# A change to a kernel

A Trainium2 kernel in raw Bass. Each change is traced through the code before it is run; then its result is given, and at the end why.

## The inputs

The reference program's inputs, by name, type and shape:

~~~text
x: float32 [3125, 128]
src: int32 [100000]
dst: int32 [100000]
edge_weight: float32 [100000]
edge_weight1: float32 [100000, 1]
L0_gnn_W1: float32 [128, 128]
L0_gnn_W2: float32 [128, 128]
L0_gnn_w_ih: float32 [384, 256]
L0_gnn_w_hh: float32 [384, 128]
L0_gnn_b_ih: float32 [384]
L0_gnn_b_hh: float32 [384]
L1_gnn_alpha_logits: float32 [4]
L2_gnn_Wq_w: float32 [128, 256]
L2_gnn_Wq_b: float32 [256]
L2_gnn_Wk_w: float32 [128, 256]
L2_gnn_Wk_b: float32 [256]
L2_gnn_Wo_w: float32 [1280, 128]
L2_gnn_Wo_b: float32 [128]
L3_gnn_msg_w1: float32 [257, 128]
L3_gnn_msg_b1: float32 [128]
L3_gnn_msg_w2: float32 [128, 128]
L3_gnn_msg_b2: float32 [128]
L3_gnn_upd_w1: float32 [256, 128]
L3_gnn_upd_b1: float32 [128]
L3_gnn_upd_w2: float32 [128, 128]
L3_gnn_upd_b2: float32 [128]
~~~

## The kernel

This version passes the check below. Parts that the changes do not touch are left out, as marked.

~~~python
import concourse.bass as bass
from concourse import mybir
from contextlib import ExitStack
F32 = mybir.dt.float32
F16 = mybir.dt.float16
BF16 = mybir.dt.bfloat16
I32 = mybir.dt.int32
ALU = mybir.AluOpType
ACT = mybir.ActivationFunctionType
AX = mybir.AxisListType
N = 3125
E = 100000
D = 128
B = 125
NB = N // B
WPB = 10
WIN = (12, 13)
NW = NB * WPB
TE = 128
CT = 7
NT = CT * 128
PAD = 4000
FAR = 100000.0
RANGE_BITS = 10
RANGE = 1 << RANGE_BITS
KW = tuple(n * NB for n in WIN)
KEVEN = KW[1] + 1
SPANS = 128
BLOCKS_AT, COUNTS_AT = 2 * SPANS, 3 * SPANS
HEADS = 2
ORDER = 4
PANELS = 5
# ... lines 33 to 37 left out
CHUNKS = [(c, min(512, N - c)) for c in range(0, N, 512)]
GROUPS = [(g, min(4, NB - g)) for g in range(0, NB, 4)]
class Counter:
    def __init__(self, eng):
        self.eng = eng
# ... lines 43 to 49 left out
        self.eng, self.sem, self.n = eng, sem, 0
# ... lines 51 to 69 left out
    def sb(self, name, shape, dt=F32):
        return self.ctx.enter_context(self.nc.sbuf_tensor(f"{self.name}_{name}", shape, dt))
    def ps(self, name="ps"):
        return self.ctx.enter_context(self.nc.psum_tensor(f"{self.name}_{name}", [128, 8, 512], F32))
    def sem(self, name):
        sem = self.nc.alloc_semaphore(f"{self.name}_{name}")
        self.sems.append(sem)
        return sem
def bc(ap, n):
    return ap.unsqueeze(2).to_broadcast([ap.shape[0], ap.shape[1], n])
SPLIT = ((0, 112), (112, B))
LANDED = 16 * len(SPLIT)
def by_parts(eng, out, in_, sem):
    for p0, p1 in SPLIT:
        eng.dma_start(out[p0:p1], in_[p0:p1]).then_inc(sem, 16)
# ... lines 85 to 90 left out
class Ranges:
    def __init__(self, eng, g, slots):
        self.eng, self.g = eng, g
        regs = [[eng.alloc_register(name=f"range{slots}_{i}_{k}") for k in range(2)] for i in range(slots + 1)]
        self.regs, self.now = regs[:slots], regs[slots]
    def load(self, i, at):
        both = self.eng.value_load(self.g.bounds[0:1, bass.ds(at, 1)], min_val=0, max_val=NT * RANGE)
        for r, val in zip(self.regs[i], (both >> RANGE_BITS, both & (RANGE - 1))):
            self.eng.reg_mov(r, val)
    def range(self, i):
        for r, val in zip(self.now, self.regs[i]):
            self.eng.reg_mov(r, val)
        return [self.eng.snap(r, min_val=0, max_val=E // TE + 1) for r in self.now]
def setup_phase(nc, g, io):
    with Phase(nc, "setup") as ph:
# ... lines 106 to 114 left out
        ones = ph.sb("ones", [128, 128])
# ... lines 116 to 120 left out
        both = ph.sb("both", [128, 4])
        ps = ph.ps()
        s_pad = ph.sem("pad")
        s_in = ph.sem("in")
        s_x = ph.sem("x")
        s_const = ph.sem("const")
        s_f = ph.sem("f")
        s_tr = ph.sem("tr")
# ... lines 129 to 132 left out
        s_row = ph.sem("row")
        s_d = ph.sem("d")
        norm = Norm(ph, g.x, g.h)
        block = ph.ctx.enter_context(nc.Block())
        @block.scalar
        def _(a):
            norm.scalar(a)
        full = E // TE
        rows, tail = full - 128 * (CT - 1), E - full * TE
        @block.sync
        def _(sp):
            by_parts(sp, g.x, io["x"].rearrange("(b p) d -> p b d", p=B), s_x)
            sp.wait_ge(s_pad, 4)
            for r, a in zip(raw, (io["dst"], io["src"], io["w"], io["ea"])):
                sp.dma_start(r[:, 0:CT - 1, :],
                             a[0:128 * (CT - 1) * TE].rearrange("(c q p) -> q c p", q=128, p=TE)).then_inc(s_in, 16)
                sp.dma_start(r[0:rows, CT - 1, :],
                             a[128 * (CT - 1) * TE:full * TE].rearrange("(q p) -> q p", p=TE)).then_inc(s_in, 16)
                sp.dma_start(r[rows:rows + 1, CT - 1, 0:tail],
                             a[full * TE:E].rearrange("(q p) -> q p", q=1)).then_inc(s_in, 16)
        @block.gpsimd
        def _(pool):
# ... lines 155 to 157 left out
            pool.memset(g.ident[:], 0.0).then_inc(s_const, 1)
# ... lines 159 to 169 left out
                          allow_small_or_imprecise_dtypes=True).then_inc(s_const, 1)
            for q in range(2):
                pool.iota(g.win_base[:, q, :], [[-sum(KW), NW // 2]], base=-q * KW[0], channel_multiplier=0,
# ... lines 173 to 178 stand in the diff
        def _(pe):
            pe.wait_ge(s_const, 12)
            pe.wait_ge(s_in, 192)
            pe.wait_ge(s_f, 2)
            for i, a in enumerate((dst_q, src_q, raw[2], raw[3])):
                for c in range(CT):
                    last = pe.transpose(ps[:, 2 * i + c // 4, (c % 4) * 128:(c % 4) * 128 + 128], a[:, c, :], g.ident[:])
                last.then_inc(s_tr, 1)
# ... lines 187 to 196 left out
            last.then_inc(s_row, 1)
        @block.vector
        def _(v):
# ... lines 200 to 241 left out
            for k in range(3):
                lo, hi = lim[:, 2 * k:2 * k + 1], lim[:, 2 * k + 1:2 * k + 2]
# ... lines 244 to 249 left out
                if k < 2:
                    do(v.tensor_tensor(hi, hi, lo, ALU.subtract))
                    do(v.tensor_scalar(hi, hi, 1.0, None, ALU.max))
                else:
                    do(v.tensor_scalar(hi, hi, 1.0, 0.0, ALU.add, ALU.max))
                do(v.scalar_tensor_tensor(both[:, k:k + 1], lo, float(RANGE), hi, ALU.mult, ALU.add))
# ... lines 256 to 262 stand in the diff
    def __init__(self, ph, x, out):
        self.x, self.out = x, out
        self.xc = ph.sb("norm_xc", [B, NB, D])
# ... lines 266 to 271 left out
        self.s_done = [ph.sem(f"norm{i}") for i in range(2)]
    def wait(self, eng):
        for sem in self.s_done:
            eng.wait_ge(sem, 1)
    def vector(self, v):
# ... lines 277 to 280 left out
        v.tensor_scalar(m[:], m[:], -1.0 / D, None, ALU.mult).then_inc(self.s_mean, 1)
# ... lines 282 to 302 left out
        for b in range(self.SCALED):
            last = a.activation(self.out[:, b, 0:D], self.xc[:, b, :], ACT.Relu, scale=self.r[:, b:b + 1])
        last.then_inc(self.s_done[1], 1)
# ... lines 306 to 324 stand in the diff
            one(2, t + 1, n)
class Counts:
    def __init__(self, eng, g):
        self.eng, self.g = eng, g
# ... lines 329 to 342 stand in the diff
            one(1, n)
            one(2, n)
def build_phase(nc, g, dr, io, w):
    with Phase(nc, "build") as ph:
# ... lines 347 to 352 left out
        adj_t = [ph.sb(f"adj_t{i}", [B, N]) for i in range(2)]
        rowsum = ph.sb("rowsum", [B, NB, NB])
        ps = ph.ps()
# ... lines 356 to 360 left out
        s_weight = ph.sem("weight")
        s_high = ph.sem("high")
        s_low = ph.sem("low")
        s_tr = ph.sem("tr")
        s_moved = [ph.sem(f"moved{i}") for i in range(2)]
        s_n1 = ph.sem("n1")
        s_n1c = ph.sem("n1c")
        s_sum = ph.sem("sum")
        s_adjout = [ph.sem(f"adjout{i}") for i in range(2)]
        s_cntout = [ph.sem(f"cntout{i}") for i in range(2)]
        s_weights = ph.sem("weights")
# ... lines 372 to 378 stand in the diff
        def weight_bank(j):
            return j % 2
        def count_bank(j):
# ... lines 382 to 384 left out
        def in_block(tile, j):
            at = (j // 2) * sum(WIN) + (j % 2) * WIN[0]
            return tile[:, :, at:at + WIN[j % 2]]
        def before(d, j, parity):
# ... lines 389 to 396 stand in the diff
                block_of(pair * 2 + 1, 1, pair)
# ... lines 398 to 404 stand in the diff
        @block.vector
        def _(v):
            spans = Spans(v, g)
            def one(q, e):
                def tile(s, t, n):
                    at = bass.ds(t, 1)
                    v.wait_ge(s_free[s], n)
                    v.tensor_scalar(lanes[s][:], g.key_id[:, 0:128], g.lane[:, at], g.one_w3[:, at],
                                    ALU.is_equal, ALU.mult).then_inc(s_lanes[s], 1)
                    v.tensor_scalar(keys[s][:, 0:KW[q] + q], g.key_id[:, 0:KW[q] + q], g.key[:, at],
                                    g.win_base[:, q, bass.ds(e, 1)], ALU.subtract, ALU.is_equal).then_inc(s_keys[s], 1)
                return tile
            def low(w, j, parity):
                v.wait_ge(s_high, w + 1)
                v.tensor_tensor(in_block(cnt[parity][1], j), in_psum(count_bank(j), j), in_block(cnt[parity][0], j),
                                ALU.subtract).then_inc(s_low, 1)
            def row_sums(f, parity, i):
                at = slice(5 * i, 5 * i + 5)
                last = v.tensor_reduce(rowsum[:, bass.ds(f, 1), at].rearrange("p a k -> p (a k)"),
                                       adj[parity][0:B, at, :], AX.X, ALU.add)
                if i == 4:
                    last.then_inc(s_sum, 1)
# ... lines 427 to 451 stand in the diff
        @block.scalar
        def _(a):
            spans = Spans(a, g)
            def tile(s, t, n):
                a.wait_ge(s_lanes[s], n)
                a.wait_ge(s_free[s], n)
                a.activation(scaled[s][:], half(lanes[s], 1), ACT.Copy,
                             scale=g.w12[:, bass.ds(t, 1)]).then_inc(s_scaled[s], 1)
            def out_of_psum(w, j, parity, d, pair):
                a.wait_ge(s_opened, w + 2)
                if j == 0 and d is not None:
                    a.wait_ge(s_cntout[parity], (pair + 1 - parity) * (2 * LANDED) + 1)
                    a.wait_ge(s_n1, d)
                    a.wait_ge(s_sum, d)
                a.activation(in_block(cnt[parity][0], j), in_psum(count_bank(j), j), ACT.Copy,
                             accum_out=g.winsum[:, bass.ds(w, 1)]).then_inc(s_high, 1)
                a.activation(in_block(adj[parity], j), in_psum(weight_bank(j), j), ACT.Copy).then_inc(s_weight, 1)
            def n1_out(f):
                a.wait_ge(s_n1, f + 2)
                a.activation(g.n1[:, bass.ds(f, 1), :].rearrange("p a k -> p (a k)"), ps[0:B, N1, 0:D + 1],
                             ACT.Copy).then_inc(s_n1c, 1)
            def copy(out, in_):
# ... lines 474 to 496 stand in the diff
        def _(pe):
            counts = Counts(pe, g)
            def one(j):
                def tile(s, n):
                    first = s == 0
# ... lines 502 to 506 left out
                    pe.matmul(ps[:, weight_bank(j), 0:KW[j % 2]], half(lanes[s], 0), keys[s][:, 0:KW[j % 2]],
                              start=first, stop=False, skip_group_check=True)
                    pe.wait_ge(s_scaled[s], n)
                    for i in range(2):
                        last = pe.matmul(ps[:, weight_bank(j), 0:KW[j % 2]], half(scaled[s], i),
                                         keys[s][:, 0:KW[j % 2]], start=False, stop=False, skip_group_check=True)
# ... lines 513 to 523 stand in the diff
                                        g.ident[0:B, 0:B])
                last.then_inc(s_tr, 1)
            def neighbours(f, parity, j):
# ... lines 527 to 533 left out
            def finish(f, parity, j):
                if j == 1:
                    pe.wait_ge(s_weight, f * WPB + WPB)
                if 1 <= j <= NG:
                    transposed_group(f, parity, j - 1)
                if j >= 1:
                    neighbours(f, parity, j)
# ... lines 541 to 556 stand in the diff
            for part in range(2):
                pe.sem_inc(s_moved[part], 1)
            blocks(pe, block_of)
            pe.drain().then_inc(s_opened, 1)
            for j in range(1, WPB):
                finish(NB - 1, 0, j)
        @block.sync
        def _(sp):
            load_gate_weights(sp, io, w, s_weights)
            for i in range(2):
                sp.sem_inc(s_adjout[i], 1)
                sp.sem_inc(s_cntout[i], 1)
            def out_of(d, parity):
                sp.wait_ge(s_high, sp.snap(d * WPB + WPB))
                sp.wait_ge(s_low, sp.snap(d * WPB + WPB))
                sp.sem_inc(s_tick, 1)
# ... lines 573 to 583 left out
            for i in range(2):
                sp.wait_ge(s_cntout[i], (NB + 1 - i) // 2 * (2 * LANDED) + 1)
                sp.wait_ge(s_adjout[i], (NB + 1 - i) // 2 * LANDED + 1)
# ... lines 587 to 589 left out
def program(nc, io, out):
    ctx = ExitStack()
    Phase.used.clear()
    with ctx:
        def sb(name, shape, dt=F32):
            return ctx.enter_context(nc.sbuf_tensor(name, shape, dt))
        g, dr, w = Obj(), Obj(), Obj()
        dr.cnt = nc.dram_tensor("cnt_panels", (2, NB, B, N), BF16, kind="Internal").ap()
        dr.adj_t = nc.dram_tensor("adj_rows", (NB, B, N), F32, kind="Internal").ap()
        dr.table = nc.dram_tensor("src_table", (N, D), F32, kind="Internal").ap()
        g.x = sb("x", [B, NB, D])
        g.h = sb("h", [B, NB, D + 1])
        g.ident = sb("ident", [128, 128])
        g.dst = sb("dst", [128, NT])
# ... lines 604 to 610 stand in the diff
        g.deg = sb("deg", [B, NB])
        g.bias_rows = sb("bias_rows", [3, BIAS_MESSAGE + D], BF16)
        with ExitStack() as gates:
# ... lines 614 to 634 left out
def bias_rows(nc, g, io, w, ph):
    n = g.bias_rows.shape[1]
    left, part, kept = (ph.sb(name, [3, n]) for name in ("bias_left", "bias_part", "bias_kept"))
# ... lines 638 to 640 left out
    def run(pool):
        for at, name in ((BIAS_QK, "Wq_b"), (BIAS_QK + HEADS * D, "Wk_b"), (BIAS_MESSAGE, "mb1")):
# ... lines 643 to 649 left out
        for i in range(3):
# ... lines 651 to 654 left out
            do(pool.tensor_scalar(part[:], part[:], g.ident[0:3, i:i + 1], None, ALU.mult))
            do(pool.tensor_copy(kept[:], part[:]) if i == 0 else
               pool.tensor_tensor(kept[:], kept[:], part[:], ALU.add))
        do(pool.tensor_copy(g.bias_rows[:], kept[:]))
    return run
# ... lines 660 to 683 stand in the diff
        if beside:
# ... lines 685 to 772 stand in the diff
        last = pe.transpose(ps[:, bank, j * B:(j + 1) * B], in_(b), ident[0:B, 0:B])
    last.then_inc(sem, 1)
# ... lines 775 to 782 left out
def weights_phase(nc, g, io, w):
    with Phase(nc, "gruw") as ph:
        wih_t = ph.sb("wih_t", [128, 2, 3 * D])
        ps = ph.ps()
        s_tr = ph.sem("tr")
# ... lines 788 to 790 left out
        block = ph.ctx.enter_context(nc.Block())
# ... lines 792 to 831 left out
        def _(a):
            a.wait_ge(s_c, 4)
            a.activation(w.alpha[:], w.alpha[:], ACT.Exp).then_inc(s_c, 1)
def gru_phase(nc, g, w, n2):
    with Phase(nc, "gru") as ph:
# ... lines 837 to 839 left out
        ones = ph.sb("ones", [3, B], BF16)
        ps = ph.ps()
        s_one = ph.sem("one")
        s_tr = ph.sem("tr")
# ... lines 844 to 849 left out
        block = ph.ctx.enter_context(nc.Block())
# ... lines 851 to 854 left out
        def _(pe):
# ... lines 856 to 862 left out
            for b in range(NB):
                at = slice(b * B, (b + 1) * B)
# ... lines 865 to 874 left out
        def _(a):
            for k, (i, b0, n) in enumerate(jobs):
                if k % 2 == 0:
                    a.wait_ge(s_tr, k + 1)
                    a.activation(tr[i][:, b0 * B:(b0 + n) * B], ps[:, k % 8, 0:n * B], ACT.Copy).then_inc(s_c[0], 1)
            for b in range(NB):
                a.wait_ge(s_g, b + 1)
                a.activation(rz[:, b, :], ps[0:B, 2 * (b % 3), 0:2 * D], ACT.Sigmoid).then_inc(s_sig, 1)
            a.wait_ge(s_t, NB)
            a.activation(t[:], t[:], ACT.Tanh).then_inc(s_nn, 1)
# ... lines 885 to 909 left out
        ones = ph.sb("ones", [B, 1])
        onerow = ph.sb("onerow", [3, B], BF16)
        ksum = ph.sb("ksum", [D, HEADS])
        ps = ph.ps()
        s_in = ph.sem("in")
        s_one = ph.sem("one")
        s_wo = ph.sem("wo")
        s_tr = ph.sem("tr")
# ... lines 918 to 929 left out
        norm = Norm(ph, g.x, g.h)
        block = ph.ctx.enter_context(nc.Block())
# ... lines 932 to 934 left out
        def _(sp):
            for i, n in enumerate(("Wq", "Wk")):
                sp.dma_start(wqk[:, i, :], io[n + "_w"]).then_inc(s_in, 16)
            sp.dma_start(a2.wo[:], io["Wo_w"].rearrange("(t p) k -> p t k", p=D)).then_inc(s_wo, 16)
            sp.dma_start(a2.wob[:], io["Wo_b"].rearrange("(a k) -> a k", a=1).to_broadcast([B, D])).then_inc(s_wo, 16)
            sp.wait_ge(s_wo, 32)
# ... lines 941 to 1035 left out
def term_phase(nc, g, dr, a2, k, last_term, panels):
    with Phase(nc, f"term{k}") as ph:
        R = 2
        PER = 5
        CUTS = 0 if last_term else NB // PER
        W = HEADS * D
        NG = len(GROUPS)
# ... lines 1043 to 1048 left out
        row = ph.sb("row", [1, B])
        most = ph.sb("most", [1, 1])
        ps = ph.ps()
        s_most = ph.sem("most")
        s_flag = ph.sem("flag")
        s_tr = ph.sem("tr")
        s_tc = ph.sem("tc")
        s_y = ph.sem("y")
# ... lines 1057 to 1061 left out
        s_row = ph.sem("row")
        s_d = ph.sem("d")
        block = ph.ctx.enter_context(nc.Block())
# ... lines 1065 to 1068 left out
            def _(sp):
                for i in range(EARLY):
                    by_parts(sp, panels.buf[i][:], dr.cnt[0, i, :, :], panels.s_in[i])
# ... lines 1072 to 1119 left out
        def _(pool):
            if k == 0:
                pool.memset(a2.xp[:, :, 0, W:W + 1], 1.0)
# ... lines 1123 to 1170 left out
def count_phase(nc, g, dr, a2, k, panels):
    R = PANELS
    STEPS = NB // R
    W = HEADS * D
    lo = D if k == 0 else 0
# ... lines 1176 to 1178 left out
        ps = ph.ps()
        s_zero = ph.sem("zero")
        s_used = [ph.sem(f"used{i}") for i in range(R)]
        s_added = [ph.sem(f"added{i}") for i in range(R)]
        s_tick = ph.sem("tick")
        block = ph.ctx.enter_context(nc.Block())
        @block.gpsimd
        def _(pool):
            pool.memset(a2.t[:], 0.0).then_inc(s_zero, 1)
        @block.sync
        def _(sp):
            nparts = sp.value_load(a2.nparts[0:1, 0:1], min_val=1, max_val=2)
            for i in range(EARLY, R):
                by_parts(sp, panel[i][:], dr.cnt[0, i, :, :], s_in[i])
            rows = dr.cnt.rearrange("q a p n -> (q a) p n")
            with sp.Fori(1, nparts * STEPS) as step:
                for i in range(R):
                    sp.wait_ge(s_used[i], step)
                    sp.sem_inc(s_tick, 1)
                    by_parts(sp, panel[i][:], rows[bass.ds(step * R + i, 1), :, :]
                             .rearrange("a p n -> p (a n)"), s_in[i])
# ... lines 1200 to 1232 left out
def combine_phase(nc, g, a2, k):
    W = HEADS * D
    with Phase(nc, f"comb{k}") as ph:
# ... lines 1236 to 1238 left out
        ps = ph.ps()
        s_one = ph.sem("one")
        s_at = ph.sem("at")
        s_free = ph.sem("free")
        s_d = ph.sem("d")
        block = ph.ctx.enter_context(nc.Block())
        K = 8
        @block.tensor
        def _(pe):
            pe.wait_ge(s_one, 1)
            for b in range(NB):
                if b >= K:
                    pe.wait_ge(s_free, b - K + 1)
                pe.matmul(ps[0:B, b % K, 0:W], onerow[:], a2.vsum[:], start=True, stop=False, skip_group_check=True)
                for h in range(HEADS):
                    at = slice(h * D, (h + 1) * D)
                    last = pe.matmul(ps[0:B, b % K, at], a2.qs_t[:, h, b * B:(b + 1) * B], a2.kv[:, at], start=False,
                                     stop=True, skip_group_check=True)
                last.then_inc(s_at, 1)
        @block.vector
        def _(v):
# ... lines 1260 to 1270 left out
            for b in range(NB):
                v.wait_ge(s_at, b + 1)
                for h in range(HEADS):
                    at = slice(h * D, (h + 1) * D)
# ... lines 1275 to 1279 left out
def message_table_phase(nc, g, dr, io, a3):
    with Phase(nc, "table") as ph:
# ... lines 1282 to 1284 left out
        ps = ph.ps()
        s_in = ph.sem("in")
        s_one = ph.sem("one")
        s_tr = ph.sem("tr")
# ... lines 1289 to 1292 left out
        norm = Norm(ph, g.x, g.h)
        block = ph.ctx.enter_context(nc.Block())
        @block.sync
        def _(sp):
            sp.dma_start(w1[:], io["mw1"][0:2 * D, :].rearrange("(a p) k -> p a k", p=D)).then_inc(s_in, 16)
            sp.dma_start(a3.q_all[B:B + 1, :, :],
                         io["mw1"][2 * D:2 * D + 1, :].unsqueeze(1).to_broadcast([1, NB, D])).then_inc(s_in, 16)
            sp.wait_ge(s_pc[0], NB)
            by_parts(sp, dr.table.rearrange("(b p) d -> p b d", p=B), src[:], s_out)
            sp.wait_ge(s_out, LANDED)
            sp.wait_ge(s_in, 32)
        @block.tensor
        def _(pe):
# ... lines 1306 to 1312 left out
            for b in range(NB):
# ... lines 1314 to 1318 left out
                pe.matmul(ps[0:B, b % 8, D:2 * D], onerow[:], g.bias_rows[:, BIAS_MESSAGE:BIAS_MESSAGE + D],
                          start=False, stop=True,
                          skip_group_check=True).then_inc(s_p, 1)
        @block.scalar
        def _(a):
            norm.scalar(a)
            for k, (b0, n) in enumerate(GROUPS):
                if k % 2 == 0:
                    a.wait_ge(s_tr, k + 1)
                    a.activation(a3.h_t[:, b0 * B:(b0 + n) * B], ps[:, k, 0:n * B], ACT.Copy).then_inc(s_c[0], 1)
            for b in range(NB):
                a.wait_ge(s_p, b + 1)
                a.activation(src[:, b, :], ps[0:B, b % 8, 0:D], ACT.Copy).then_inc(s_pc[0], 1)
        @block.vector
        def _(v):
            v.memset(onerow[:], 1.0).then_inc(s_one, 1)
            norm.vector(v)
            for k, (b0, n) in enumerate(GROUPS):
                if k % 2 == 1:
                    v.wait_ge(s_tr, k + 1)
                    v.tensor_copy(a3.h_t[:, b0 * B:(b0 + n) * B], ps[:, k, 0:n * B]).then_inc(s_c[1], 1)
            for b in range(NB):
                v.wait_ge(s_pc[0], b + 1)
                v.tensor_copy(a3.q_all[0:B, b, :], ps[0:B, b % 8, D:2 * D]).then_inc(s_pc[1], 1)
def edge_phase(nc, g, dr, a3):
    S = 5
    with Phase(nc, "edge") as ph:
        idx = [ph.sb(f"idx{s}", [128, 1], I32) for s in range(S)]
        rows = [ph.sb(f"rows{s}", [128, D]) for s in range(S)]
# ... lines 1348 to 1351 left out
        ps = ph.ps()
        s_lane = ph.sem("lane")
        s_idx = [ph.sem(f"idx{s}") for s in range(S)]
        s_rows = [ph.sem(f"rows{s}") for s in range(S)]
        s_hot = [ph.sem(f"hot{s}") for s in range(S)]
        s_tr = [ph.sem(f"tr{s}") for s in range(S)]
# ... lines 1358 to 1360 left out
        s_sum = [ph.sem(f"sum{s}") for s in range(S)]
        s_out = ph.sem("out")
        s_tick = ph.sem("tick")
        block = ph.ctx.enter_context(nc.Block())
        SUMS = S
# ... lines 1366 to 1372 stand in the diff
        def _(pool):
            pool.iota(lane_id[:], [[1, B]], base=0, channel_multiplier=0,
# ... lines 1375 to 1381 stand in the diff
                    pool.wait_ge(s_idx[s], n)
                    pool.sem_inc(s_tick, 1)
                    pool.indirect_dma_start(rows[s][:], None, dr.table,
                                            bass.IndirectOffsetOnAxis(ap=idx[s][:], axis=0)).then_inc(s_rows[s], 16)
            with pool.Fori(0, NB) as d:
                tiles(pool, ranges, d, gather)
        @block.vector
# ... lines 1389 to 1395 stand in the diff
                    n = rounds.next()
                    def index(s):
                        v.wait_ge(s_pre[s], n)
                        v.tensor_copy(idx[s][:], g.src_idx[:, bass.ds(t + s, 1)]).then_inc(s_idx[s], 1)
                    index(0)
                    index(1)
                    for s in range(S):
                        at = bass.ds(t + s, 1)
                        v.wait_ge(s_sum[s], n)
                        v.tensor_scalar(hot[s][:, 0:B], lane_id[:], g.dst[:, at], g.block_base[:, bass.ds(d, 1)],
                                        ALU.subtract, ALU.is_equal)
                        v.tensor_copy(hot[s][:, B:B + 1], g.ea[:, at]).then_inc(s_hot[s], 1)
                        if s + 2 < S:
                            index(s + 2)
                tiles(v, ranges, d, one_hot)
        @block.tensor
# ... lines 1412 to 1418 stand in the diff
                pe.sem_inc(s_pre[s], 1)
            with pe.Fori(0, NB) as d:
                def turned(s, n):
                    pe.wait_ge(s_hot[s], n)
                    pe.transpose(ps[0:B + 1, s, 0:128], hot[s][:], g.ident[:]).then_inc(s_tr[s], 1)
                def before_relu(s, n, landed):
# ... lines 1425 to 1428 left out
                    pe.matmul(ps[:, s, 128:256], g.ident[:], rows[s][:], start=False, stop=True).then_inc(s_pre[s], 1)
                def summed(s, n, start=False, stop=False):
                    pe.wait_ge(s_act[s], n)
                    pe.matmul(ps[:, SUMS, 0:B], act[s][:], hot[s][:, 0:B], start=start, stop=stop,
                              skip_group_check=True).then_inc(s_sum[s], 1)
                def messages(t, first):
# ... lines 1435 to 1442 left out
                    for s in range(S):
# ... lines 1444 to 1448 left out
                        if s >= 1:
                            summed(s - 1, n, start=first and s == 1)
                tiles(pe, ranges, d, messages)
                summed(S - 1, pe.snap(rounds.reg), stop=True)
        @block.scalar
# ... lines 1454 to 1460 stand in the diff
                a.activation(a3.agg_t[:, bass.ds(d * B, B)], ps[:, SUMS, 0:B], ACT.Copy).then_inc(s_out, 1)
            def block_of(d, before):
                def steps(t, first):
                    n = rounds.next()
                    def turned(s):
                        a.wait_ge(s_tr[s], n)
                        a.activation(hot_t[s][:], ps[0:B + 1, s, 0:128], ACT.Copy).then_inc(s_hot_t[s], 1)
# ... lines 1468 to 1482 left out
def update_phase(nc, g, io, a3, out):
    with Phase(nc, "upd") as ph:
# ... lines 1485 to 1495 left out
        ps = ph.ps()
        s_in = ph.sem("in")
        s_t = ph.sem("t")
        s_tc = ph.sem("tc")
# ... lines 1500 to 1506 left out
        s_x = ph.sem("x")
        s_out = ph.sem("out")
        block = ph.ctx.enter_context(nc.Block())
        @block.sync
        def _(sp):
            sp.dma_start(mw2[:], io["mw2"]).then_inc(s_in, 16)
            sp.dma_start(mb2[:], io["mb2"].rearrange("(k a) -> k a", a=1)).then_inc(s_in, 16)
            sp.dma_start(uw1[:], io["uw1"].rearrange("(a p) k -> p a k", p=D)).then_inc(s_in, 16)
            sp.dma_start(ub1[:], io["ub1"].rearrange("(k a) -> k a", a=1)).then_inc(s_in, 16)
            sp.dma_start(uw2[:], io["uw2"]).then_inc(s_in, 16)
            sp.dma_start(ub2[:], io["ub2"].rearrange("(a k) -> a k", a=1).to_broadcast([B, D])).then_inc(s_in, 16)
            sp.wait_ge(s_x, 1)
            by_parts(sp, out.rearrange("(b p) d -> p b d", p=B), g.x[:], s_out)
            sp.wait_ge(s_out, LANDED)
        @block.tensor
        def _(pe):
# ... lines 1523 to 1528 left out
            for k, (b0, n) in enumerate(GROUPS):
                at = slice(b0 * B, (b0 + n) * B)
# ... lines 1531 to 1546 left out
        def _(a):
            a.wait_ge(s_in, 96)
            for k, (b0, n) in enumerate(GROUPS):
                a.wait_ge(s_u, k + 1)
                if k >= 2:
                    a.wait_ge(s_o, k - 1)
                a.activation(u[k % 2][:, 0:n * B], ps[:, k % 2, 0:n * B], ACT.Relu, bias=ub1[:]).then_inc(s_uc, 1)
# ... lines 1554 to 1585 left out
        def sb(name, shape, dt=F32):
            return ctx.enter_context(nc.sbuf_tensor(name, shape, dt))
# ... lines 1588 to 1602 left out
        def sb(name, shape, dt=F32):
            return ctx.enter_context(nc.sbuf_tensor(name, shape, dt))
# ... lines 1605 to 1627 left out
        def sb(name, shape, dt=F32):
            return ctx.enter_context(nc.sbuf_tensor(name, shape, dt))
# ... lines 1630 to 1658 left out
~~~

## The check

Each version is built for the chip and then run in the instruction-level simulator with its race detector on. The run must end, and the outputs must be finite and agree with the reference within bounds. A version can fail by a data race, a semaphore race, a deadlock, NaN or inf, wrong values, a read of memory that it has not written, or a refusal by the build. The simulator fills memory that was never written with NaN and refuses most reads of bytes that still belong to an earlier tile.

## Change 1, to the kernel above

~~~diff
--- before.py
+++ after.py
@@ -173,6 +173,8 @@
                           allow_small_or_imprecise_dtypes=True)
             pool.iota(g.block_base[:], [[-B, NB]], base=0, channel_multiplier=0,
                       allow_small_or_imprecise_dtypes=True)
+            pool.memset(g.spans[:], 0)
+            pool.memset(g.counts[:], 0)
             pool.memset(ones[:], 1.0).then_inc(s_const, 1)
             pool.memset(g.h[:, :, D:D + 1], 1.0).then_inc(s_const, 1)
         @block.tensor
@@ -256,7 +258,13 @@
             do(v.scalar_tensor_tensor(both[:, 3:4], lim[:, 1:2], float(RANGE), lim[:, 3:4], ALU.mult, ALU.add))
             v.memset(t1[:, 0:1], 0.0).then_inc(s_lim, 1)
             v.wait_ge(s_row, 1)
-            v.tensor_copy(g.bounds[:], ps[0:1, 4, 0:512])
+            row = ps[0:1, 4, :]
+            v.tensor_copy(g.spans[0:1, 2:2 + NW].rearrange("a (e q) -> a e q", q=2),
+                          row[:, 0:2 * SPANS].rearrange("a (q e) -> a e q", q=2)[:, 0:NW // 2, :])
+            v.tensor_copy(g.counts[0:1, 0:WPB // 2], row[:, COUNTS_AT:COUNTS_AT + WPB // 2])
+            v.tensor_copy(g.counts[0:1, 8:8 + 144].rearrange("a (p i) -> a p i", i=12)[:, :, 0:WPB],
+                          row[:, COUNTS_AT + WPB // 2:COUNTS_AT + NW // 2].rearrange("a (p i) -> a p i", i=WPB))
+            v.tensor_copy(g.bounds[:], row[:, BLOCKS_AT:BLOCKS_AT + SPANS])
 class Norm:
     SQUARES = 18
     SCALED = 10
@@ -306,19 +314,19 @@
 class Spans:
     def __init__(self, eng, g):
         self.eng, self.g = eng, g
-        self.regs = [[eng.alloc_register(name=f"span{i}_{k}") for k in range(2)] for i in range(4)]
+        self.regs = [eng.alloc_register(name=f"span{i}") for i in range(4)]
         self.now = [eng.alloc_register(name=f"span_now{k}") for k in range(2)]
         self.pairs = Counter(eng)
-    def load(self, i, q, e):
-        both = self.eng.value_load(self.g.bounds[0:1, bass.ds(q * SPANS + e, 1)], min_val=0, max_val=NT * RANGE)
-        lo, end = self.regs[i % 4]
-        self.eng.reg_mov(lo, both >> RANGE_BITS)
-        self.eng.reg_mov(end, (both >> RANGE_BITS) + ((both + 1) & (RANGE - 2)) + 1)
-    def tiles(self, i, w, one):
-        for r, val in zip(self.now, self.regs[i % 4]):
-            self.eng.reg_mov(r, val)
+        eng.load(self.regs, g.spans[0:1, 0:4])
+    def tiles(self, d, j, parity, w, one):
+        i = (j if parity else j + 2) % 4
+        both = self.eng.snap(self.regs[i], min_val=0, max_val=NT * RANGE)
+        self.eng.reg_mov(self.now[0], both >> RANGE_BITS)
+        self.eng.reg_mov(self.now[1], (both >> RANGE_BITS) + ((both + 1) & (RANGE - 2)) + 1)
         lo, end = (self.eng.snap(r, min_val=0, max_val=NT - 2) for r in self.now)
         one(0, lo, w + 1)
+        if i == 3:
+            self.eng.load(self.regs, self.g.spans[0:1, bass.ds(d * WPB + (j + 3), 4)])
         with self.eng.Fori(lo + 1, end, 2) as t:
             n = self.pairs.next()
             one(1, t, n)
@@ -329,14 +337,19 @@
         self.regs = [eng.alloc_register(name=f"count{i}") for i in range(4)]
         self.now = eng.alloc_register(name="count_now")
         self.pairs = Counter(eng)
-    def load(self, i, e):
-        both = self.eng.value_load(self.g.bounds[0:1, bass.ds(COUNTS_AT + e, 1)], min_val=0, max_val=NT * RANGE)
-        for k, n in enumerate((both >> RANGE_BITS, both & (RANGE - 1))):
-            self.eng.reg_mov(self.regs[(i + k) % 4], (n + 1) >> 1)
-    def tiles(self, i, w, one, after_first):
-        self.eng.reg_mov(self.now, self.regs[i % 4])
+        eng.load(self.regs, g.counts[0:1, 0:4])
+    def tiles(self, j, parity, pair, w, one, before_first, after_first):
+        turn = j if parity in (None, 1) else j + WPB
+        both = self.eng.snap(self.regs[turn // 2 % 4], min_val=0, max_val=NT * RANGE)
+        n = both & (RANGE - 1) if turn % 2 else both >> RANGE_BITS
+        self.eng.reg_mov(self.now, (n + 1) >> 1)
         pairs = self.eng.snap(self.now, min_val=1, max_val=NT)
+        before_first()
         one(0, w + 1)
+        if parity is None and turn in (7, 9):
+            self.eng.load(self.regs, self.g.counts[0:1, 4:8] if turn == 7 else self.g.counts[0:1, 8:12])
+        elif parity is not None and turn in (7, 15, 19):
+            self.eng.load(self.regs, self.g.counts[0:1, bass.ds(pair * 12 + {7: 12, 15: 16, 19: 20}[turn], 4)])
         after_first()
         with self.eng.Fori(0, pairs):
             n = self.pairs.next()
@@ -372,7 +385,8 @@
         s_tick = ph.sem("tick")
         block = ph.ctx.enter_context(nc.Block())
         NG = len(GROUPS)
-        OF = [(NG + 1) // 2, NG // 2]
+        MOVES = [[2, 6], [0, 1, 3, 4, 5]]
+        OF = [len(m) for m in MOVES]
         N1_UP_TO = [0, 4, 7, 10, 13, 16, 19, 22, 25, 25]
         SUM_AT = (2, 4, 6, 8, 9)
         TR, N1 = 4, 7
@@ -389,8 +403,6 @@
             if j > 0:
                 return j - 1, parity or 0, d
             return WPB - 1, 1 - (parity or 0), d - 1
-        def turn(j, parity):
-            return j + WPB * (parity or 0)
         def blocks(eng, block_of):
             block_of(0, None, 0)
             with eng.Fori(0, NB // 2) as pair:
@@ -398,7 +410,7 @@
                 block_of(pair * 2 + 2, 0, pair)
         def move(eng, copy, f, parity, pair, part, i):
             b0, n = GROUPS[i]
-            if i < 2:
+            if i == MOVES[part][0]:
                 eng.wait_ge(s_adjout[parity], pair * LANDED + 1)
             eng.wait_ge(s_tr, f * NG + (i + 1))
             copy(adj_t[parity][:, b0 * B:(b0 + n) * B], ps[0:B, TR + i % 3, 0:n * B]).then_inc(s_moved[part], 1)
@@ -427,25 +439,22 @@
             def block_of(d, parity, pair):
                 for j in range(WPB):
                     w, e = d * WPB + j, d * (WPB // 2) + j // 2
-                    spans.tiles(turn(j, parity), w, one(j % 2, e))
-                    spans.load(turn(j, parity) + 2, j % 2, e + 1)
+                    spans.tiles(d, j, parity, w, one(j % 2, e))
                     if parity is not None:
-                        if 1 <= j <= NG and j % 2:
+                        if 1 <= j <= NG and j - 1 in MOVES[0]:
                             move(v, v.tensor_copy, d - 1, 1 - parity, pair, 0, j - 1)
                         if j in SUM_AT:
                             row_sums(d - 1, 1 - parity, SUM_AT.index(j))
                     if j or parity is not None:
                         jb, pb, _ = before(d, j, parity)
                         low(w - 1, jb, pb)
-            for j in range(2):
-                spans.load(j, j, 0)
             v.sem_inc(s_sum, 1)
             blocks(v, block_of)
             low(NW - 1, WPB - 1, 0)
             v.wait_ge(s_weight, NW)
             for i in range(5):
                 row_sums(NB - 1, 0, i)
-            for i in range(0, NG, 2):
+            for i in MOVES[0]:
                 move(v, v.tensor_copy, NB - 1, 0, NB // 2, 0, i)
             v.wait_ge(s_sum, NB + 1)
             v.tensor_reduce(g.wsum_src[:], rowsum[:].rearrange("p f h -> p h f"), AX.X, ALU.add)
@@ -474,23 +483,20 @@
                 return a.activation(out, in_, ACT.Copy)
             def block_of(d, parity, pair):
                 for j in range(WPB):
-                    w, e = d * WPB + j, d * (WPB // 2) + j // 2
-                    spans.tiles(turn(j, parity), w, tile)
+                    w = d * WPB + j
+                    spans.tiles(d, j, parity, w, tile)
                     if j or parity is not None:
                         jb, pb, db = before(d, j, parity)
                         out_of_psum(w - 1, jb, pb, db if parity is not None else None, pair)
                     if parity is not None:
-                        if 1 <= j <= NG and j % 2 == 0:
+                        if 1 <= j <= NG and j - 1 in MOVES[1]:
                             move(a, copy, d - 1, 1 - parity, pair, 1, j - 1)
                         if j == WPB - 1:
                             n1_out(d - 1)
-                    spans.load(turn(j, parity) + 2, j % 2, e + 1)
-            for j in range(2):
-                spans.load(j, j, 0)
             a.sem_inc(s_n1c, 1)
             blocks(a, block_of)
             out_of_psum(NW - 1, WPB - 1, 0, None, None)
-            for i in range(1, NG, 2):
+            for i in MOVES[1]:
                 move(a, copy, NB - 1, 0, NB // 2, 1, i)
             n1_out(NB - 1)
         @block.tensor
@@ -513,11 +519,10 @@
                     last.then_inc(s_free[s], 1)
                 return tile
             def transposed_group(f, parity, i):
-                if i < 3:
-                    part = (0, 0, 1)[i]
-                    pe.wait_ge(s_moved[part], f * OF[part] + 1)
-                else:
-                    pe.wait_ge(s_moved[(i - 3) % 2], f * OF[(i - 3) % 2] + ((i - 3) // 2 + 2))
+                held = i - 3 if i >= 3 else (6, 4, 5)[i]
+                part = 0 if held in MOVES[0] else 1
+                nth = MOVES[part].index(held) + 1 if i >= 3 else 0
+                pe.wait_ge(s_moved[part], f * OF[part] + (nth + 1))
                 b0, n = GROUPS[i]
                 for k in range(n):
                     last = pe.transpose(ps[0:B, TR + i % 3, k * B:(k + 1) * B], adj[parity][0:B, b0 + k, :],
@@ -541,16 +546,14 @@
             def block_of(d, parity, pair):
                 for j in range(WPB):
                     w = d * WPB + j
-                    if j >= 2 or parity is not None:
-                        pe.wait_ge(s_low, w - 1)
-                        pe.wait_ge(s_weight, w - 1)
+                    def before_first():
+                        if j >= 2 or parity is not None:
+                            pe.wait_ge(s_low, w - 1)
+                            pe.wait_ge(s_weight, w - 1)
                     def after_first():
                         if parity is not None:
                             finish(d - 1, 1 - parity, j)
-                    counts.tiles(turn(j, parity), w, one(j), after_first)
-                    if j % 2 == 0:
-                        counts.load(turn(j, parity) + 2, d * (WPB // 2) + (j // 2 + 1))
-            counts.load(0, 0)
+                    counts.tiles(j, parity, pair, w, one(j), before_first, after_first)
             pe.sem_inc(s_n1, 1)
             for s in range(SLOTS):
                 pe.sem_inc(s_free[s], 1)
@@ -604,7 +607,9 @@
         g.src_idx = sb("src_idx", [128, NT], I32)
         g.ea = sb("ea", [128, NT])
         g.block_base = sb("block_base", [128, NB])
-        g.bounds = sb("bounds", [1, 4 * SPANS], I32)
+        g.bounds = sb("bounds", [1, SPANS], I32)
+        g.spans = sb("spans", [1, 260], I32)
+        g.counts = sb("counts", [1, 160], I32)
         g.n1 = sb("n1", [B, NB, D + 1])
         g.wsum_src = sb("wsum_src", [B, NB])
         g.winsum = sb("winsum", [128, NW])
@@ -660,24 +665,23 @@
 def spmm_t_phase(nc, g, dr, name, y_in, y, hops, scale=None, alpha=None, aside=None,
                  normed=False):
     R = 5
-    STEPS = NB // R
+    UP = list(range(NB))
+    NG = len(GROUPS)
+    ROWS = [UP[::-1] if h % 2 else UP for h in range(hops)]
+    LAST = [list(range(NG))[::-1] if h % 2 == 0 else list(range(NG)) for h in range(hops)]
+    SPARE = 7
     with Phase(nc, name) as ph:
         rows = [ph.sb(f"rows{i}", [B, N]) for i in range(R)]
-        y_one = [ph.sb(f"y_one{i}", [B, D]) for i in range(R)]
         y_t = ph.sb("y_t", [D, N])
         ps = ph.ps()
         s_row = [ph.sem(f"row{i}") for i in range(R)]
         s_used = [ph.sem(f"used{i}") for i in range(R)]
-        s_one = [ph.sem(f"one{i}") for i in range(R)]
-        s_tick = ph.sem("tick")
         s_sum = ph.sem("sum")
         s_tc = [ph.sem(f"tc{i}") for i in range(2)]
         s_tr = ph.sem("tr")
         s_y = [ph.sem(f"y{i}") for i in range(2)]
         s_x = ph.sem("x")
-        NG = len(GROUPS)
-        CHUNKS_OF = [(len(CHUNKS) + 1 - i) // 2 for i in range(2)]
-        GROUPS_OF = [(NG + 1 - i) // 2 for i in range(2)]
+        OF = [(NG + 1) // 2, NG // 2]
         beside = aside(ph) if aside else None
         norm = Norm(ph, g.x, y_in) if normed else None
         block = ph.ctx.enter_context(nc.Block())
@@ -685,88 +689,94 @@
             @block.gpsimd
             def _(pool):
                 beside(pool)
-        def moved_back(eng, copy, hop, part):
-            eng.wait_ge(s_sum, hop + 1)
-            for k in range(part, len(CHUNKS), 2):
-                c, n = CHUNKS[k]
-                copy(y_t[:, c:c + n], ps[:, k, 0:n]).then_inc(s_tc[part], 1)
-            for k in range(part, NG, 2):
-                b0, n = GROUPS[k]
-                eng.wait_ge(s_tr, hop * NG + (k + 1))
-                if alpha is not None and k < 2:
-                    eng.wait_ge(s_x, hop + 1)
-                copy(y[:, b0:b0 + n, 0:D],
-                     ps[0:B, k, 0:n * D].rearrange("p (a k) -> p a k", k=D)).then_inc(s_y[part], 1)
+        def bank_of_turn(h, i):
+            return SPARE if i == 0 else LAST[h][i - 1]
+        def loads(h, r):
+            per = NB // R
+            turn = ROWS[h].index(r) // R
+            return turn + 1 if h == 0 else per + (h - 1) * (per - 1) + turn
+        def uses(h, r):
+            last = sum(ROWS[i][-1] % R == r % R for i in range(h))
+            return h * (NB // R) + ROWS[h].index(r) // R - last
         @block.sync
         def _(sp):
-            with sp.Fori(0, hops) as hop:
-                with sp.Fori(0, STEPS) as o:
-                    for i in range(R):
-                        sp.wait_ge(s_used[i], sp.snap(hop * STEPS + o + 1))
-                        sp.sem_inc(s_tick, 1)
-                        by_parts(sp, rows[i][:], dr.adj_t[bass.ds(o * R + i, 1), :, :]
-                                 .rearrange("a p n -> p (a n)"), s_row[i])
+            for h in range(hops):
+                for r in ROWS[h]:
+                    if h and ROWS[h].index(r) < R:
+                        continue
+                    if uses(h, r):
+                        sp.wait_ge(s_used[r % R], uses(h, r))
+                    by_parts(sp, rows[r % R][:], dr.adj_t[r, :, :], s_row[r % R])
+        @block.tensor
+        def _(pe):
+            if norm:
+                norm.wait(pe)
+            for h in range(hops):
+                for at, r in enumerate(ROWS[h]):
+                    pe.wait_ge(s_row[r % R], loads(h, r) * LANDED)
+                    order = LAST[h]
+                    if at == 0 and h:
+                        order = LAST[h - 1][-1:] + LAST[h - 1][:-1]
+                    for c in order:
+                        b0, n = GROUPS[c]
+                        if at == 0 and h:
+                            i = LAST[h - 1].index(c) + 1 if c != LAST[h - 1][-1] else 0
+                            pe.wait_ge(s_y[i % 2], (h - 1) * OF[i % 2] + i // 2 + 1)
+                        last = pe.matmul(ps[:, c, 0:n * B], y_in[:, r, 0:D], rows[r % R][:, b0 * B:(b0 + n) * B],
+                                         start=at == 0, stop=at == NB - 1, skip_group_check=True)
+                        if at == NB - 1:
+                            last.then_inc(s_sum, 1)
+                    if at < NB - 1:
+                        last.then_inc(s_used[r % R], 1)
+                for i, k in enumerate(LAST[h]):
+                    b0, n = GROUPS[k]
+                    if i == 0 and h:
+                        pe.wait_ge(s_y[0], (h - 1) * OF[0] + 1)
+                    pe.wait_ge(s_tc[i % 2], h * OF[i % 2] + i // 2 + 1)
+                    for j in range(n):
+                        last = pe.transpose(ps[0:B, bank_of_turn(h, i), j * D:(j + 1) * D],
+                                            y_t[:, (b0 + j) * B:(b0 + j + 1) * B], g.ident[:])
+                    last.then_inc(s_tr, 1)
+        def moved_back(eng, copy, h, part):
+            def turned(i):
+                b0, n = GROUPS[LAST[h][i]]
+                eng.wait_ge(s_tr, h * NG + i + 1)
+                if alpha is not None and i < 2:
+                    eng.wait_ge(s_x, h + 1)
+                copy(y[:, b0:b0 + n, 0:D], ps[0:B, bank_of_turn(h, i), 0:n * D].rearrange("p (a k) -> p a k", k=D),
+                     b0, n).then_inc(s_y[part], 1)
+            mine = list(range(part, NG, 2))
+            for at, i in enumerate(mine):
+                b0, n = GROUPS[LAST[h][i]]
+                eng.wait_ge(s_sum, h * NG + i + 1)
+                copy(y_t[:, b0 * B:(b0 + n) * B], ps[:, LAST[h][i], 0:n * B], None, n).then_inc(s_tc[part], 1)
+                if at >= 2:
+                    turned(mine[at - 2])
+            for i in mine[-2:]:
+                turned(i)
         @block.scalar
         def _(a):
-            def ones(hop, o):
-                for i in range(R):
-                    a.wait_ge(s_used[i], a.snap(hop * STEPS + o + 1))
-                    a.activation(y_one[i][:], y_in[:, bass.ds(o * R + i, 1), 0:D].rearrange("p a k -> p (a k)"),
-                                 ACT.Copy).then_inc(s_one[i], 1)
-            def hop_of(hop):
-                with a.Fori(0, STEPS) as o:
-                    ones(hop, o)
-                moved_back(a, lambda out, in_: a.activation(out, in_, ACT.Copy), hop, 0)
             if norm:
                 norm.scalar(a)
-                norm.wait(a)
-            hop_of(0)
-            if hops > 1:
-                with a.Fori(1, hops) as hop:
-                    for part in range(2):
-                        a.wait_ge(s_y[part], hop * GROUPS_OF[part])
-                    hop_of(hop)
-        @block.tensor
-        def _(pe):
-            for i in range(R):
-                pe.sem_inc(s_used[i], 1)
-            def products(hop, o, first):
-                for i in range(R):
-                    pe.wait_ge(s_row[i], (hop * STEPS + o + 1) * LANDED)
-                    pe.wait_ge(s_one[i], hop * STEPS + o + 1)
-                    for k, (c, n) in enumerate(CHUNKS):
-                        last = pe.matmul(ps[:, k, 0:n], y_one[i][:], rows[i][:, c:c + n], start=first and i == 0,
-                                         stop=False, skip_group_check=True)
-                    last.then_inc(s_used[i], 1)
-            with pe.Fori(0, hops) as hop:
-                products(hop, 0, True)
-                with pe.Fori(1, STEPS) as o:
-                    products(hop, o, False)
-                pe.drain().then_inc(s_sum, 1)
-                for part in range(2):
-                    pe.wait_ge(s_tc[part], (hop + 1) * CHUNKS_OF[part])
-                for k, (b0, n) in enumerate(GROUPS):
-                    for j in range(n):
-                        last = pe.transpose(ps[0:B, k, j * D:(j + 1) * D], y_t[:, (b0 + j) * B:(b0 + j + 1) * B], g.ident[:])
-                    last.then_inc(s_tr, 1)
-                for part in range(2):
-                    pe.wait_ge(s_y[part], (hop + 1) * GROUPS_OF[part])
+            for h in range(hops):
+                moved_back(a, lambda out, in_, b0, n: a.activation(out, in_, ACT.Copy), h, 0)
         @block.vector
         def _(v):
             if norm:
                 norm.vector(v)
                 norm.wait(v)
             if alpha is not None:
-                v.scalar_tensor_tensor(g.x[:], y_in[:, :, 0:D], alpha[:, 0:1], g.x[:], ALU.mult, ALU.add).then_inc(s_x, 1)
-            with v.Fori(0, hops) as hop:
-                moved_back(v, v.tensor_copy, hop, 1)
+                v.scalar_tensor_tensor(g.x[:], y_in[:, :, 0:D], alpha[:, 0:1], g.x[:], ALU.mult,
+                                       ALU.add).then_inc(s_x, 1)
+            for h in range(hops):
+                moved_back(v, lambda out, in_, b0, n: v.tensor_copy(out, in_), h, 1)
                 for part in range(2):
-                    v.wait_ge(s_y[part], (hop + 1) * GROUPS_OF[part])
+                    v.wait_ge(s_y[part], (h + 1) * OF[part])
                 if scale is not None:
                     v.tensor_tensor(y[:, :, 0:D], y[:, :, 0:D], bc(scale, D), ALU.mult)
                 if alpha is not None:
-                    v.wait_ge(s_x, hop + 1)
-                    v.scalar_tensor_tensor(g.x[:], y[:, :, 0:D], alpha[:, bass.ds(hop + 1, 1)], g.x[:], ALU.mult,
+                    v.wait_ge(s_x, h + 1)
+                    v.scalar_tensor_tensor(g.x[:], y[:, :, 0:D], alpha[:, h + 1:h + 2], g.x[:], ALU.mult,
                                            ALU.add).then_inc(s_x, 1)
 def transposed(pe, ps, bank, in_, ident, blocks, sem):
     for j, b in enumerate(blocks):
@@ -1366,7 +1376,7 @@
         def tiles(eng, ranges, d, body):
             lo, hi = ranges.range(0)
             body(lo, True)
-            ranges.load(0, d + (BLOCKS_AT + 1))
+            ranges.load(0, d + 1)
             with eng.Fori(lo + S, hi, S) as t:
                 body(t, False)
         @block.gpsimd
@@ -1375,7 +1385,7 @@
                       allow_small_or_imprecise_dtypes=True).then_inc(s_lane, 1)
             rounds = Counter(pool)
             ranges = Ranges(pool, g, 1)
-            ranges.load(0, BLOCKS_AT)
+            ranges.load(0, 0)
             def gather(t, first):
                 n = rounds.next()
                 for s in range(S):
@@ -1389,7 +1399,7 @@
         def _(v):
             rounds = Counter(v)
             ranges = Ranges(v, g, 1)
-            ranges.load(0, BLOCKS_AT)
+            ranges.load(0, 0)
             v.wait_ge(s_lane, 1)
             with v.Fori(0, NB) as d:
                 def one_hot(t, first):
@@ -1412,7 +1422,7 @@
         def _(pe):
             rounds = Counter(pe)
             ranges = Ranges(pe, g, 1)
-            ranges.load(0, BLOCKS_AT)
+            ranges.load(0, 0)
             so_far = pe.alloc_register()
             for s in range(S):
                 pe.sem_inc(s_sum[s], 1)
@@ -1454,7 +1464,7 @@
         def _(a):
             rounds = Counter(a)
             ranges = Ranges(a, g, 1)
-            ranges.load(0, BLOCKS_AT)
+            ranges.load(0, 0)
             a.sem_inc(s_out, 1)
             def sums_of(d, n):
                 a.wait_ge(s_sum[S - 1], n)
~~~

### Trace

1. Hunks in order.
- Setup, Pool: memsets of `g.spans` and `g.counts` before the `ones` memset.
- Setup, Vector: the row in PSUM bank 4 is split into `g.spans`, `g.counts` and a smaller `g.bounds`.
- `Spans` and `Counts`: four packed registers, refilled by `eng.load` of four words.
- Build: `MOVES` and `OF` redistribute transpose evacuations (banks 4 to 6, `s_moved`). `turn` and the separate loads go.
- Sizes: `g.bounds` [1,128], `g.spans` [1,260], `g.counts` [1,160].
- `spmm_t_phase`: unrolled hops, alternating row order, five rows kept between hops, `y_one` gone, sums by group in banks 0 to 6, bank 7 spare.
- Edge: range indices lose `BLOCKS_AT`.

2. Setup copies. Is every element in range?
- Spans: destination `2:2 + NW` is 2..251, 125 pairs. The source, q-major in 128s, becomes window w = 2e+q at `spans[2+w]`.
- Counts: `counts[0:5]` holds e = 0..4. `8:152` is 12 rows of 12 words, ten of them filled from 120 words, e = 5..124.
- Bounds takes words 256..383, and `row` has 512.

Each is one PSUM input written to I32 in SBUF, which Vector may do. The shapes agree.

3. Could the Pool memsets land after the Vector copies? They carry no increment, but they precede `pool.memset(ones[:], 1.0).then_inc(s_const, 1)`. The spans sit on partition 0, which core 0 serves; the GPSIMD page of the Trainium skill has each core take the next instruction after its share of the last. The `ones` increment therefore follows them. `pe.wait_ge(s_const, 12)` precedes `s_row`, and Vector waits `s_row`. The Pool increments in lines 159 to 169 are partly left out, so that 12 includes `ones` rests on the unseen count. The four new copies write disjoint words and read only PSUM, so they need no wait between them.

4. Span registers. The initial load gives [0, 0, w0, w1].
- First block, parity None: j=0 uses i=2 (w0), j=1 uses i=3 (w1), then loads word 4, windows 2..5. j=5 loads 8 (windows 6..9), and j=9 has i=3 and loads 12 (windows 10..13).
- d=1, parity 1: j=0 uses i=0, w10. j=3 loads 16, j=7 loads 20 (windows 18..21), j=9 uses i=1, w19.
- d=2, parity 0: j=0 uses i=2, w20.
- d=24: j=9 uses w249 and loads 252..255, inside 260 and cleared by the memset.

Does the refill clobber bounds still in use? `lo, end` are snapped from `self.now`, not from `self.regs`, before the refill.

5. Count registers. Initial e0..3 serve turns 0..7.
- Turn 7 loads 4:8, so turn 8 reads regs[0] = e4. Turn 9 loads 8:12 = e5..8.
- Pair 0: turns 0..7 use e5..8. Turn 7 loads 12:16 = e9..12, and turn 8 reads e9. Turn 10 reads regs[1] = e10 (w20). Turn 15 loads 16:20, e13, e14 and two pads; turns 16 and 18 read regs[0] and regs[1]. Turn 19 loads 20:24 = e15..18.
- Pair 11: turn 19 loads 152:156, inside 160.

The even turn takes the high field, as the packing `lim[:, 1:2] * RANGE + lim[:, 3:4]` has it. The moved waits run in `before_first()`, still ahead of `one(0, w + 1)`.

6. Evacuation in build. `GROUPS` has seven entries. Vector takes groups 2 and 6, Scalar 0, 1, 3, 4, 5. Banks repeat modulo 3: group 0 follows 6, 1 follows 4, 2 follows 5, which is `(6, 4, 5)[i]`. For f=1, group 0 waits `s_moved[0]` >= 3: one seed plus two moves of f=0. Group 1 waits `s_moved[1]` >= 6: one plus five. Within f, group 3 waits 5f+2 (group 0), group 4 5f+3, group 5 waits 2f+2 on Vector (group 2), group 6 5f+4 (group 3, index 2). All name the true holder.

Deadlock? PE turns group j-1 at step j, and its holder j-4 is moved at step j-3, so nothing circular arises. The first move per part waits `s_adjout` by `i == MOVES[part][0]`, hence both engines wait before writing `adj_t`. The tail on Vector and Scalar covers all seven groups. Sync's use of `s_moved` (573 to 583) is left out; a formula in `OF` follows the new lengths.

7. Row slots in `spmm_t_phase`. Hop 0 loads r=0..24, waiting r//5 uses. Hop 1 runs 24..0 and skips loading 24..20, still in slots 4..0.
- Row 19, slot 4: `uses` = 5+1-1 = 5. Increments: four in hop 0 (row 24 gives none), one for row 24 in hop 1.
- Row 18, slot 3: 6, and six come.
- Hop 2, row 5, slot 0: 10+1-1 = 10. Actual: 5 + 4 + 1.
- `loads`: hop 1 row 24 gives 5, row 19 gives 6; hop 2 row 0 gives 9, equal to 5+4.

Can a later DMA fill an earlier wait? A reload waits for PE's use, which follows full landing of both parts, so only one load per slot is pending.

8. Sums, banks and transposes. Last-row sums follow `LAST[h]`, so `s_sum >= h*7+i+1` names the right group. For hop 0 `LAST` is 6..0. Turn 0 goes to bank 7, turn 1 to bank 6, whose sums were evacuated at turn 0 (`s_tc[0]` >= 1, already waited). Turn 6 goes to bank 1. Bank 0 holds only group 0's sums, evacuated before turn 6 by `s_tc[0]` >= 4.

Hop 1 starts with c=0: it waits `s_y[0]` >= 1, meaning group 6, row 24, is in `y`, just the row read. c=6 maps to i=1 and waits `s_y[1]` >= 1, the drain of bank 6. c=1 maps to i=6 and waits `s_y[0]` >= 4. By the second row every part of `y` is there. Hop 2 begins at row 0, with `LAST[1][0]` = 0, matching. Each bank's group starts with its own `start`, so no zero region clears another open group. No two engines share a bank at once.

9. Could evacuation stall? Scalar copies turns 0, 2, 4, drains turn 0, copies 6, drains 2, then 4 and 6. PE's turn 0 needs only `s_tc[0]` >= 1, turn 1 `s_tc[1]` >= 1; Vector copies 1, 3, 5 before its first drain. PE needs no `s_y` inside the hop beyond the previous hop's. No cycle appears.

10. Overwrites. `y` is written only after `s_tr`, behind all matmuls of that hop in PE order. Vector's read of old `y` is guarded by `s_x >= h + 1` at i=0 on Scalar and i=1 on Vector: hop 1 waits 2, one seed and hop 0's update. The next `y_t` write waits `s_sum` of the next hop, issued after this hop's transposes; the tensor page keeps matmuls in program order to completion. With Norm, PE waits both `s_done`, so Scalar's later writes are ordered through PE although its own `norm.wait` went.

11. Space and the rest. Persistent buffers grow from 2048 to 2192 bytes, while `y_one` frees 2560 in spmm; the full total cannot be formed. Edge index d+1 reaches 25 of 128. For the four-register `load`, the Trainium skill does not say how many registers are allowed; nothing printed contradicts it.

12. Weighing. No fault was followed to failure. The riskiest new access is PE's early start of a hop on `y` and reused banks; it is closed by `pe.wait_ge(s_y[i % 2], (h - 1) * OF[i % 2] + i // 2 + 1)`. Residual doubt lies in the unseen `s_const` count, the sync lines and the vector load form. The forecast is a pass.

Verdict before the run: it passes the check (chance of passing: 84 in 100).

### Result

The version passed the check. It also gave the right result on a Trainium2 chip.

## Why change 1 passed

A near version read memory that it had not written, or went out of bounds:

~~~text
RuntimeError: Attempt to read data for sbuf tensor spans (id: 14) accessed memory that's partially uninitialized
~~~

From that version to this one:

~~~diff
--- before.py
+++ after.py
@@ -174,4 +174,6 @@
             pool.iota(g.block_base[:], [[-B, NB]], base=0, channel_multiplier=0,
                       allow_small_or_imprecise_dtypes=True)
+            pool.memset(g.spans[:], 0)
+            pool.memset(g.counts[:], 0)
             pool.memset(ones[:], 1.0).then_inc(s_const, 1)
             pool.memset(g.h[:, :, D:D + 1], 1.0).then_inc(s_const, 1)
@@ -337,5 +339,5 @@
         self.pairs = Counter(eng)
         eng.load(self.regs, g.counts[0:1, 0:4])
-    def tiles(self, j, parity, pair, w, one, after_first):
+    def tiles(self, j, parity, pair, w, one, before_first, after_first):
         turn = j if parity in (None, 1) else j + WPB
         both = self.eng.snap(self.regs[turn // 2 % 4], min_val=0, max_val=NT * RANGE)
@@ -343,9 +345,10 @@
         self.eng.reg_mov(self.now, (n + 1) >> 1)
         pairs = self.eng.snap(self.now, min_val=1, max_val=NT)
+        before_first()
         one(0, w + 1)
         if parity is None and turn in (7, 9):
             self.eng.load(self.regs, self.g.counts[0:1, 4:8] if turn == 7 else self.g.counts[0:1, 8:12])
         elif parity is not None and turn in (7, 15, 19):
-            self.eng.load(self.regs, self.g.counts[0:1, bass.ds(pair * 12 + (8 + 4 * ((turn + 1) // 7)), 4)])
+            self.eng.load(self.regs, self.g.counts[0:1, bass.ds(pair * 12 + {7: 12, 15: 16, 19: 20}[turn], 4)])
         after_first()
         with self.eng.Fori(0, pairs):
@@ -544,11 +547,12 @@
                 for j in range(WPB):
                     w = d * WPB + j
-                    if j >= 2 or parity is not None:
-                        pe.wait_ge(s_low, w - 1)
-                        pe.wait_ge(s_weight, w - 1)
+                    def before_first():
+                        if j >= 2 or parity is not None:
+                            pe.wait_ge(s_low, w - 1)
+                            pe.wait_ge(s_weight, w - 1)
                     def after_first():
                         if parity is not None:
                             finish(d - 1, 1 - parity, j)
-                    counts.tiles(j, parity, pair, w, one(j), after_first)
+                    counts.tiles(j, parity, pair, w, one(j), before_first, after_first)
             pe.sem_inc(s_n1, 1)
             for s in range(SLOTS):
~~~

The new place that could break most easily is the packed table read four words at a time. The setup copy writes only `g.spans[0:1, 2:2 + NW]`, words 2 to 251 of 260. `Spans` starts with `eng.load(self.regs, g.spans[0:1, 0:4])`, which takes words 0 and 1 as padding. The last refill, at d = 24 and j = 9, starts at 24 * 10 + 12 and takes words 252 to 255. Both reads touch words that no copy fills, and the values are never used as spans.

`pool.memset(g.spans[:], 0)` writes them first. The near version lacks that line, and its message names `spans` as partially uninitialized. The message gives no instruction; the initial load of words 0 to 3, two unwritten and two written, is the likely reader. The deciding rule comes from the check: every byte that a register load like these reads must have been written, used or not.

`g.counts` has the same need: the copies leave words 5 to 7 unwritten, and `self.g.counts[0:1, 4:8]` reads them. Its memset covers them; that read failing alone is not run.

The same diff holds two more changes that the message does not concern. The near version's `8 + 4 * ((turn + 1) // 7)` gives 16 at turn 19, where the table needs 20, and PE's two waits move into `before_first`. Neither was run alone.

The memsets precede `pool.memset(ones[:], 1.0).then_inc(s_const, 1)`. PE waits for `s_const` before the increment of `s_row` that Vector awaits, so the zeros come before the copies, given the partly unprinted count of 12.

The trace in hindsight. The forecast was right. Steps 2 and 4 decided it: words 2 to 251 written, 252 to 255 read and "cleared by the memset", and the first registers taken as [0, 0, w0, w1]. Step 5 traced the count refills but did not say that `4:8` includes unwritten words. Step 12 named the early start of a hop as the riskiest access, while the near version broke at the padding. Step 3 rested on the partly left-out `s_const` count, step 6 on unseen sync lines, and step 11 on an unstated register limit. The pass settles all three for this build and test. Steps 8 and 10 did not ask about a `scale` applied while PE starts the next hop; the callers are not printed.

To carry over. When single-word table reads become four-word loads, compare the first and last load with the exact words written, and find an ordered write for every padding word even if its value is never used.
